# A change to a kernel

A Trainium2 kernel in raw Bass. Each change is traced through the code before it is run; then its result is given, and at the end why.

## The inputs

From the reference program:

~~~python
kernel_name = 'mk_conv_preact_d2_conv_nchw384_r4_f1eb52'
~~~

The reference program's inputs, by name, type and shape:

~~~text
x: float32 [32, 96, 56, 56]
L0_conv_weight: float32 [96, 1, 31, 31]
L0_conv_bias_term: float32 [96]
L1_conv_ln1_s: float32 [96]
L1_conv_ln1_b: float32 [96]
L1_conv_wq: float32 [96, 96]
L1_conv_bq: float32 [96]
L1_conv_wk: float32 [96, 96]
L1_conv_bk: float32 [96]
L1_conv_wv: float32 [96, 96]
L1_conv_bv: float32 [96]
L1_conv_wo: float32 [96, 96]
L1_conv_bo: float32 [96]
L1_conv_ln2_s: float32 [96]
L1_conv_ln2_b: float32 [96]
L1_conv_w1: float32 [96, 384]
L1_conv_b1: float32 [384]
L1_conv_w2: float32 [384, 96]
L1_conv_b2: float32 [96]
~~~

## The kernel

This version passes the check below. Parts that the changes do not touch are left out, as marked.

~~~python
from contextlib import ExitStack
import numpy as np
import concourse.bass as bass
from concourse import mybir
F32 = mybir.dt.float32
ALU = mybir.AluOpType
ACT = mybir.ActivationFunctionType
AX = mybir.AxisListType
P = 128
BATCH, C, HW = 32, 96, 56
NPIX = HW * HW
KS, PAD = 31, 15
GROUPS, GC = 32, 3
BR, BC = 16, 8
NYB, NXB = 4, 7
ROWS_LAST = HW - (NYB - 1) * BR
STRIPE = BR * HW
STRIPE_LAST = ROWS_LAST * HW
PITCH = KS + BC
WROWS = KS + 2 * BR
WLEN = WROWS * PITCH + 2 * BC
TLEN = (3 * BR - 1) * PITCH + 5 * BC
WIN, NWIN = 7, 8
SHIFT = 3
TOK = WIN * WIN
NT = NWIN * TOK
HEADS, DH, MLP = 12, 8, 384
QG, HPG = 2, 6
QR = P // QG
GRP = HPG * DH
NM = MLP // P
PAIRS = NWIN // 2
WS = 64
XW = HW + SHIFT
VA = DH + 1
CONST = {}
# ... lines 37 to 41 left out
NCONST = _n
# ... lines 43 to 45 left out
    def put(name, a):
        lo, hi = CONST[name]
        t[:a.shape[0], lo:hi] = a
# ... lines 49 to 57 left out
def conv_pass(nc, x, weight, conv_bias, const, wpad, x1, gn2):
    B = 4
    NIT = GROUPS // B
    XR = 4
    with ExitStack() as ctx:
        def sb(name, shape):
            return ctx.enter_context(nc.sbuf_tensor(name, shape, F32))
        def sem(name):
            return ctx.enter_context(nc.semaphore(name))
        cst = sb("a_const", [P, NCONST])
        xin = sb("xin", [P, XR, GC, STRIPE])
        xn = sb("xn", [P, 2, GC, NXB, BR * BC])
        x1t = sb("x1t", [P, 2, GC, STRIPE])
        blocks = sb("blocks", [P, 2, NXB, (NYB + 2) * BATCH])
        toep = sb("toep", [P, 3, TLEN])
        junk = sb("junk", [P, GC, STRIPE])
        sums = sb("sums", [P, 2, 2])
        mom = sb("mom", [P, 2, 4])
        aff = sb("aff", [P, 2, 2])
# ... lines 77 to 80 left out
        eps = sb("a_eps", [P, 1])
        wst = sb("wst", [C, KS * KS])
        wpd = sb("wpd", [C, WLEN])
        ps_conv = ctx.enter_context(nc.psum_tensor("ps_conv", [P, 4, 512], F32))
        ps_tr = ctx.enter_context(nc.psum_tensor("ps_tr", [P, 4, 512], F32))
        x_loaded = [sem(f"x_loaded{r}") for r in range(XR)]
        t_loaded = [sem(f"t_loaded{r}") for r in range(3)]
        x1_stored = [sem(f"x1_stored{r}") for r in range(2)]
        const_loaded, w_loaded, w_padded, wpad_stored = (sem(n) for n in ("const_loaded", "w_loaded", "w_padded",
                                                                          "wpad_stored"))
        zeroed, eps_set, xn_zeroed = sem("zeroed"), sem("eps_set"), sem("xn_zeroed")
        var_tmp, fin_w = sem("var_tmp"), sem("fin_w")
        summed = sem("summed")
        sums_done, moments, var_done, log_done, std_done, affine = (sem(n) for n in (
            "sums_done", "moments", "var_done", "log_done", "std_done", "affine"))
        normed, tin_ps, tin_done, conv_ps, x1_done, x1_cleared, sums1_done = (sem(n) for n in (
# ... lines 97 to 99 left out
        def cc(name, rows=P):
            lo, hi = CONST[name]
            return cst[0:rows, lo:hi]
        def steps(eng, step):
            for s in range(B):
                step(0, s)
            with eng.Fori(1, NIT, 1) as i:
                for s in range(B):
                    step(i, s)
            for s in range(2):
                step(NIT, s)
        def ok(i, k, n):
            if isinstance(i, int):
                return 0 <= n * i + k < n * NIT
            return True
        def dram_rows(t, ch, last):
            src = t[:, bass.ds(ch, 1), :, :].rearrange("b c h w -> b (c h w)")
            if last:
                return src[:, (NYB - 1) * STRIPE:]
            return src[:, 0:(NYB - 1) * STRIPE].rearrange("b (y s) -> y b s", y=NYB - 1)
        def settled(pool):
            pool.nop(nofuse=True)
        block = ctx.enter_context(nc.Block())
        @block.sync
        def _(sp):
            sp.dma_start(cst[:, :], const).then_inc(const_loaded, 16)
            sp.dma_start(biasb[:, :], conv_bias.rearrange("(a c) -> a c", a=1).broadcast_to((P, C))).then_inc(
                const_loaded, 16)
            sp.dma_start(wst[:, :], weight.rearrange("c a h w -> c (a h w)")).then_inc(w_loaded, 16)
            sp.wait_ge(w_padded, 1)
            sp.dma_start(wpad, wpd[:, :]).then_inc(wpad_stored, 16)
            sp.wait_ge(wpad_stored, 16)
            def step(i, s):
                if ok(i, s, B):
                    if not isinstance(i, int) or i:
                        sp.wait_ge(x1_done, 3 * (B * i + s) - 3 * XR + 3)
                    for ch in range(GC):
                        c = GC * (B * i + s) + ch
                        sp.dma_start(xin[0:96, s, ch, :], dram_rows(x, c, False)).then_inc(x_loaded[s], 16)
                        sp.dma_start(xin[96:P, s, ch, 0:STRIPE_LAST], dram_rows(x, c, True)).then_inc(
                            x_loaded[s], 16)
                if ok(i, s - 1, B):
                    for ch in range(GC):
                        c = GC * (B * i + s - 1) + ch
                        if not (isinstance(i, int) and c < 3):
                            sp.wait_ge(conv_ps, c - 2)
                        src = wpad[bass.ds(c, 1), :]
                        src = bass.AP(src.tensor, src.offset, [[PITCH, BR], [1, BC], [1, TLEN]])
                        sp.dma_start(toep[:, ch, 0:TLEN], src).then_inc(t_loaded[ch], 16)
            steps(sp, step)
        @block.gpsimd
        def _(pool):
            pool.memset(wpd[:, :], 0.0).then_inc(zeroed, 1)
            for r in range(2):
                for e in (0, NYB + 1):
                    ins = pool.memset(blocks[:, r, :, e * BATCH:(e + 1) * BATCH], 0.0)
            ins.then_inc(xn_zeroed, 1)
            pool.wait_ge(xn_zeroed, 1)
            pool.memset(xin[96:P, :, :, STRIPE_LAST:], 0.0)
            pool.memset(xn[96:P, :, :, :, ROWS_LAST * BC:], 0.0).then_inc(xn_zeroed, 1)
            def step(i, s):
                if ok(i, s, B):
                    g = B * i + s
                    pool.wait_ge(affine, g + 1)
                    if not (isinstance(i, int) and g < 2):
                        pool.wait_ge(tin_ps, 3 * g - 3)
                    settled(pool)
                    for ch in range(GC):
                        for r, n in ((slice(0, 96), BR), (slice(96, P), ROWS_LAST)):
                            src = xin[r, s, ch, 0:n * HW].rearrange("p (y b c) -> p y b c", y=n, b=NXB)
                            dst = xn[r, s % 2, ch, :, 0:n * BC].rearrange("p b (y c) -> p y b c", y=n)
                            ins = pool.tensor_scalar(dst, src, aff[r, s % 2, 0:1], aff[r, s % 2, 1:2], ALU.mult,
                                                     ALU.add)
                    ins.then_inc(normed, 1)
                if ok(i, s - 2, B):
                    g = B * i + s - 2
                    pool.wait_ge(x1_done, 3 * g + 3)
                    settled(pool)
                    pool.memset(x1t[96:P, s % 2, :, STRIPE_LAST:], 0.0).then_inc(x1_cleared, 1)
                    for ch in range(GC):
                        c = GC * g + ch
                        pool.dma_start(dram_rows(x1, c, False), x1t[0:96, s % 2, ch, :]).then_inc(
                            x1_stored[s % 2], 16)
                        pool.dma_start(dram_rows(x1, c, True), x1t[96:P, s % 2, ch, 0:STRIPE_LAST]).then_inc(
                            x1_stored[s % 2], 16)
            steps(pool, step)
            for r in range(2):
                pool.wait_ge(x1_stored[r], 96 * (GROUPS // 2))
        @block.scalar
        def _(act):
            act.wait_ge(xn_zeroed, 2)
            act.wait_ge(eps_set, 1)
            def stats(i, before, src, dst, done):
                if not isinstance(i, int) or before:
                    act.wait_ge(summed, before)
                act.activation(junk[:, :, :], src, ACT.Copy, accum_out=dst[0]).then_inc(summed, 1)
                act.wait_ge(summed, before + 1)
                act.activation(junk[:, :, :], src, ACT.Square, accum_out=dst[1]).then_inc(summed, 1)
                act.wait_ge(summed, before + 2)
                act.nop().then_inc(done, 1)
            def groups_before(i, s, off):
                n = B * i + s - off
                return min(max(n, 0), GROUPS) if isinstance(i, int) else n
            def step(i, s):
                g = B * i + s
                if ok(i, s, B):
                    act.wait_ge(x_loaded[s], 96 * (i + 1))
                    if not (isinstance(i, int) and g < 2):
                        act.wait_ge(moments, g - 1)
                    stats(i, 2 * (groups_before(i, s, 0) + groups_before(i, s, 2)), xin[:, s],
                          [sums[:, s % 2, q:q + 1] for q in range(2)], sums_done)
                if ok(i, s, B):
                    act.wait_ge(var_done, g + 1)
                    act.activation(mom[:, s % 2, 3:4], mom[:, s % 2, 2:3], ACT.Ln, bias=eps[:, :]).then_inc(
                        log_done, 1)
                    act.wait_ge(log_done, g + 1)
                    act.activation(aff[:, s % 2, 0:1], mom[:, s % 2, 3:4], ACT.Exp, scale=-0.5).then_inc(
                        std_done, 1)
                if ok(i, s - 2, B):
                    act.wait_ge(x1_cleared, g - 1)
                    stats(i, 2 * (groups_before(i, s, -1) + groups_before(i, s, 2)), x1t[:, s % 2],
                          [sums1[:, q, bass.ds(g - 2, 1)] for q in range(2)], sums1_done)
            steps(act, step)
            act.wait_ge(fin_v, 2)
            act.activation(mom1[:, 3, :], mom1[:, 2, :], ACT.Ln, bias=eps[0:C, :]).then_inc(fin_a, 1)
            act.wait_ge(fin_a, 1)
            act.activation(gn2[:, 0, :], mom1[:, 3, :], ACT.Exp, scale=-0.5).then_inc(fin_a, 1)
        @block.vector
        def _(dve):
# ... lines 229 to 234 left out
            def step(i, s):
                g = B * i + s
                for ch in range(GC):
                    k = GC * (s - 1) + ch
                    c = GC * (g - 1) + ch
                    if ch == 1 and ok(i, s, B):
                        pm = ps_tr[:, 2 + s % 2, 0:2]
                        m = mom[:, s % 2]
                        dve.wait_ge(moments, g + 1)
# ... lines 244 to 250 left out
                        dve.tensor_tensor(m[:, 2:3], m[:, 2:3], m[:, 1:2], ALU.add).then_inc(var_done, 1)
                        dve.wait_ge(std_done, g + 1)
                        dve.scalar_tensor_tensor(aff[:, s % 2, 1:2], m[:, 0:1], -1.0, aff[:, s % 2, 0:1], ALU.mult,
                                                 ALU.mult).then_inc(affine, 1)
                    if ok(i, k + 1, GC * B):
                        par = (k + 1) % 2
                        dve.wait_ge(tin_ps, c + 2)
                        if not (isinstance(i, int) and c + 1 < 2):
                            dve.wait_ge(conv_ps, c)
                        dve.tensor_copy(
                            blocks[:, par, :, BATCH:(NYB + 1) * BATCH],
                            ps_tr[:, 0:2, :].rearrange("p a (b n) -> p (a b) n", n=P)[:, 0:NXB]).then_inc(tin_done, 1)
                    if ok(i, k, GC * B):
                        gs = s - 1
                        if ch == 0 and not (isinstance(i, int) and B * i + gs < 2):
# ... lines 266 to 294 left out
        def _(pe):
            pe.wait_ge(const_loaded, 32)
            def step(i, s):
                g = B * i + s
                for ch in range(GC):
                    k = GC * (s - 1) + ch
                    c = GC * (g - 1) + ch
                    if ok(i, k + 1, GC * B):
                        ch1, gs = (ch + 1) % GC, s - 1 if ch < GC - 1 else s
                        if ch1 == 0:
                            pe.wait_ge(normed, B * i + gs + 1)
                        if not (isinstance(i, int) and c + 1 < 1):
                            pe.wait_ge(tin_done, c + 1)
                        for b in range(NXB):
                            ins = pe.transpose(ps_tr[:, b // 4, (b % 4) * P:(b % 4 + 1) * P], xn[:, gs % 2, ch1, b, :],
                                               cc("ident"))
                        ins.then_inc(tin_ps, 1)
                    if ok(i, k, GC * B):
                        par = k % 2
                        t_turn = B * i + s - 1
                        pe.wait_ge(t_loaded[ch], 16 * (t_turn + 1))
                        pe.wait_ge(tin_done, c + 1)
                        if not (isinstance(i, int) and c < 2):
                            pe.wait_ge(x1_done, c - 1)
                        for dy in (0, -1, 1):
                            for b in range(NXB):
                                x0, x1e = max(0, BC * (b - 2)), min(HW, BC * (b + 3))
                                last = dy == 1 and b == NXB - 1
                                for h in range(2):
                                    y0 = max(BR // 2 * h, 1 if dy == 1 else 0)
                                    y1 = min(BR // 2 * (h + 1), BR - 1 if dy == -1 else BR)
                                    out = ps_conv[:, 2 * par + h, 0:STRIPE // 2].rearrange("p (y x) -> p y x", x=HW)
                                    ins = pe.matmul(
                                        out[:, y0 - BR // 2 * h:y1 - BR // 2 * h, x0:x1e],
                                        blocks[:, par, b, BATCH * (1 + dy):BATCH * (1 + dy) + P],
                                        toeplitz(toep[:, ch, :], dy, b, y0, y1, x0, x1e),
                                        start=(dy == 0 and b == 0), stop=last, skip_group_check=True)
                        ins.then_inc(conv_ps, 1)
                    if ch == 0 and ok(i, s, B):
                        pe.wait_ge(sums_done, g + 1)
                        if not (isinstance(i, int) and g < 2):
                            pe.wait_ge(var_done, g - 1)
                        pe.matmul(ps_tr[:, 2 + s % 2, 0:2], cc("samebatch"), sums[:, s % 2, :],
                                  start=True, stop=True).then_inc(moments, 1)
            steps(pe, step)
            pe.wait_ge(fin_v, 1)
            for q in range(2):
                ins = pe.matmul(ps_tr[0:C, 0, q * BATCH:(q + 1) * BATCH], sums1c[:, q, :], cc("batchsum"), start=True,
                                stop=True)
            ins.then_inc(fin_p, 1)
def toeplitz(t, dy, b, y0, y1, x0, x1):
    off = PITCH * (2 * BR - 1 + BR * dy - y0) + BC * b + 3 * BC - 1 - x0
    return bass.AP(t.tensor, t.offset + off, [t.ap[0], [-PITCH, y1 - y0], [-1, x1 - x0]])
def window_pass(nc, x1, out, prm, const, gn2):
    B = NWIN
    LOAD, QKV, ATT, PROJ, MLPS = range(5)
    with ExitStack() as ctx:
        def sb(name, shape):
            return ctx.enter_context(nc.sbuf_tensor("b_" + name, shape, F32))
        def sem(name):
            return ctx.enter_context(nc.semaphore(name))
        cst = sb("const", [P, NCONST])
        wraw = sb("wraw", [C, 3, C])
        woraw = sb("woraw", [C, C])
# ... lines 359 to 364 left out
        cols = sb("cols", [P, 16])
        LN1S, LN1B, LN2S, LN2B, BV, BO, B2, BQ, BK, B1, EPS, BVT = 0, 1, 2, 3, 4, 5, 6, 7, 8, 9, 12, 13
        xs = sb("xs", [C, B, WIN, XW])
        t0 = sb("t0", [C, B, NT])
        gnc = sb("gnc", [C, 2])
        sq = sb("sq", [C, NT])
# ... lines 371 to 384 left out
        ot = sb("ot", [C, PAIRS, 2, TOK])
        t1 = sb("t1", [C, 2, NT])
# ... lines 387 to 389 left out
        ps_s = ctx.enter_context(nc.psum_tensor("ps_s", [P, QG, 512], F32))
        ps_t = ctx.enter_context(nc.psum_tensor("ps_t", [P, 2, 512], F32))
        ps_pv = ctx.enter_context(nc.psum_tensor("ps_pv", [P, 512], F32))
        ps_xc = ctx.enter_context(nc.psum_tensor("ps_xc", [P, 512], F32))
        ps_ring = [ctx.enter_context(nc.psum_tensor(f"ps_ring{r}", [P, 512], F32)) for r in range(2)]
# ... lines 395 to 400 left out
        S = {n: sem("b_" + n) for n in names}
        def cc(name, rows=P):
            lo, hi = CONST[name]
            return cst[0:rows, lo:hi]
        def strip(i, s, off):
            n = B * i + s - off
            if isinstance(i, int) and not 0 <= n < BATCH * B:
                return None
            return n
        def steps(eng, step):
            for s in range(B):
                step(0, s)
            with eng.Fori(1, BATCH, 1) as i:
                for s in range(B):
                    step(i, s)
            for s in range(MLPS):
                step(BATCH, s)
        def after(eng, i, name, count):
            if not isinstance(i, int) or count > 0:
                eng.wait_ge(S[name], count)
        USES = [("w1a", MLPS, "gelu_done", 3, 1), ("w1b", MLPS, "gelu_done", 3, 2), ("w1c", MLPS, "gelu_done", 3, 3),
                ("var1", QKV, "lg1", 1, 1), ("ot", PROJ, "ot_done", 1, 1), ("q", QKV, "q_done", 1, 1),
                ("k", QKV, "k_done", 1, 1), ("wo", PROJ, "t1_done", 1, 1), ("v", QKV, "v_done", 1, 1),
                ("w2", MLPS, "y_done", 1, 1), ("var2", PROJ, "lg2", 1, 1)]
        NU = len(USES)
        def bank(s, use):
            u = [x[0] for x in USES].index(use)
            return ps_ring[(NU * s + u) % 2]
        def wait_bank(pe, i, s, use):
            u = NU * s + [x[0] for x in USES].index(use) - 2
            while True:
                _, off, name, per, nth = USES[u % NU]
                n = strip(i, u // NU, off)
                if n is not None:
                    pe.wait_ge(S[name], per * n + nth)
                    return
                u -= 2
                if isinstance(i, int) and B * i + u // NU < 0:
                    return
        def tokens(t):
            return t[:, :, SHIFT:SHIFT + HW].rearrange("c y (w x) -> c w y x", x=WIN)
        def windows(t):
            return t.rearrange("c (w y x) -> c w y x", y=WIN, x=WIN)
        def rows(t, img, sl):
            r0 = SHIFT + WIN * sl
            parts = [(0, r0, min(WIN, HW - r0))]
            if r0 + WIN > HW:
                parts.append((HW - r0, 0, r0 + WIN - HW))
            im = t[bass.ds(img, 1), :, :, :].rearrange("b c h w -> c (b h) w")
            return [(d, n, im[:, r:r + n, :]) for d, r, n in parts]
        def settled(pool):
            pool.nop(nofuse=True)
        NPAR = 21
        block = ctx.enter_context(nc.Block())
        @block.sync
        def _(sp):
            def load(dst, src):
                sp.dma_start(dst, src).then_inc(S["par_loaded"], 16)
                count[0] += 1
            count = [0]
            sp.wait_ge(S["zeroed_v"], 1)
            load(cst[:, :], const)
            for j, n in enumerate(("wq", "wk", "wv")):
                load(wraw[:, j, :], prm[n])
            load(woraw[:, :], prm["wo"])
            load(w1raw[:, :], prm["w1"])
            load(w2[:, :, :], prm["w2"].rearrange("(m p) n -> p m n", p=P))
            for j, n in ((LN1S, "ln1_s"), (LN1B, "ln1_b"), (LN2S, "ln2_s"), (LN2B, "ln2_b"), (BV, "bv"), (BO, "bo"),
                         (B2, "b2")):
                load(cols[0:C, j:j + 1], prm[n].rearrange("(c a) -> c a", a=1))
            for j, n in ((BQ, "bq"), (BK, "bk")):
                for g in range(QG):
                    load(cols[QR * g:QR * g + GRP, j:j + 1],
                         prm[n].rearrange("(g c a) -> g c a", g=QG, a=1)[g])
            for m in range(NM):
                load(cols[:, B1 + m:B1 + m + 1], prm["b1"].rearrange("(m p a) -> m p a", p=P, a=1)[m])
            assert count[0] == NPAR, count
            def step(i, s):
                n = strip(i, s, LOAD)
                if n is not None:
                    after(sp, i, "out_done", n - B + 1)
                    for d, cnt, src in rows(x1, i, s):
                        sp.dma_start(xs[:, s, d:d + cnt, 0:HW], src).then_inc(x_loaded[s], 16)
                n = strip(i, s, MLPS)
                if n is not None:
                    sp.wait_ge(S["out_done"], n + 1)
                    sl = (s - MLPS) % B
                    for d, cnt, dst in rows(out, i + (s - MLPS) // B, sl):
                        sp.dma_start(dst, outs[:, sl % 2, d:d + cnt, 0:HW]).then_inc(stored[sl % 2], 16)
            steps(sp, step)
            sp.wait_ge(stored[0], 16 * BATCH * 4)
            sp.wait_ge(stored[1], 16 * BATCH * 5)
# ... lines 493 to 537 left out
        def _(act):
# ... lines 539 to 541 left out
            def inv_std(n, var, var_ready, lg_done, r_done):
                act.wait_ge(S[var_ready], n + 1)
                act.activation(lg[:, :], var[0:C, 0:NT], ACT.Ln, bias=cols[0:C, EPS:EPS + 1]).then_inc(S[lg_done], 1)
                act.wait_ge(S[lg_done], n + 1)
                return act.activation(rstd[:, :], lg[:, :], ACT.Exp, scale=-0.5).then_inc(S[r_done], 1)
            def turned(i, m, p):
                if m is None:
                    return
                act.wait_ge(S["t_ps"], PAIRS * m + p + 1)
                after(act, i, "pv_ps", PAIRS * m + p - 1)
                act.activation(pt[:, p % 2, :, :, 0:TOK],
                               ps_t[:, :, :].rearrange("k a (b w t) -> k (a b) w t", b=4, w=2)[:, 0:HEADS // 2, :, 0:TOK],
                               ACT.Copy).then_inc(S["pt_done"], 1)
            def exps(i, m, p):
                if m is None:
                    return
                act.wait_ge(S["sub_done"], PAIRS * m + p + 1)
                after(act, i, "t_ps", PAIRS * m + p - 1)
                act.activation(probs[:, p % 2, :, 0:TOK], ss[:, p % 2, :, :], ACT.Exp,
                               scale=float(DH) ** -0.5).then_inc(S["exp_done"], 1)
            def step(i, s):
                qkv, att, proj, mlps = (strip(i, s, x) for x in (QKV, ATT, PROJ, MLPS))
                if qkv is not None:
                    act.wait_ge(S["xc1"], qkv + 1)
                    after(act, i, "var2", qkv - (PROJ - QKV))
                    act.activation(sq[:, :], ps_xc[0:C, 0:NT], ACT.Square).then_inc(S["sq1"], 1)
                turned(i, proj, PAIRS - 1)
                exps(i, att, 0)
                if mlps is not None:
                    for m, use in enumerate(("w1a", "w1b", "w1c")):
                        act.wait_ge(S["w1_ps"], NM * mlps + m + 1)
                        if m == 0:
                            after(act, i, "w2_ps", mlps)
                        if m == NM - 1:
                            turned(i, att, 0)
                        act.activation(mid[:, m, :], bank(s, use)[:, 0:NT], ACT.Gelu_apprx_tanh,
                                       bias=cols[:, B1 + m:B1 + m + 1]).then_inc(S["gelu_done"], 1)
                    act.preload_act_table_set("natural_log_exp_and_others")
                if qkv is not None:
                    after(act, i, "h2_done", qkv - (PROJ - QKV))
                    inv_std(qkv, bank(s, "var1"), "var1", "lg1", "rstd1")
                if mlps is None:
                    turned(i, att, 0)
                exps(i, att, 1)
                turned(i, att, 1)
                exps(i, att, 2)
                if qkv is not None:
                    act.wait_ge(S["k_ps"], qkv + 1)
                    after(act, i, "kd_done", qkv)
                    act.activation(k[:, :, :], bank(s, "k")[:, 0:NT].rearrange("p (w t) -> p w t", t=TOK),
                                   ACT.Identity, bias=cols[:, BK:BK + 1]).then_inc(S["k_done"], 1)
                turned(i, att, 2)
                exps(i, att, 3)
                if proj is not None:
                    act.wait_ge(S["xc2"], proj + 1)
                    act.wait_ge(S["var1"], qkv + 1 if qkv is not None else BATCH * B)
                    act.activation(sq[:, :], ps_xc[0:C, 0:NT], ACT.Square).then_inc(S["sq2"], 1)
                    act.wait_ge(S["h1_done"], qkv + 1 if qkv is not None else BATCH * B)
                    inv_std(proj, bank(s, "var2"), "var2", "lg2", "rstd2")
            steps(act, step)
        @block.vector
        def _(dve):
            dve.memset(wqkraw[:, :, :], 0.0)
            dve.memset(cols[:, :], 0.0).then_inc(S["zeroed_v"], 1)
            dve.wait_ge(S["par_loaded"], 16 * NPAR)
            dve.memset(cols[:, EPS:EPS + 1], 1e-6)
# ... lines 608 to 629 left out
            def shift_scores(i, m, p):
                if m is None:
                    return
                scores = ps_s[:, :, 0:HPG * TOK].rearrange("q g (j t) -> q g j t", j=HPG)
                dve.wait_ge(S["s_ps"], PAIRS * m + p + 1)
                dve.tensor_reduce(mx[:, p % 2, :].rearrange("q (g j) -> q g j", g=QG), scores, AX.X,
                                  ALU.max).then_inc(S["mx_done"], 1)
                dve.wait_ge(S["mx_done"], PAIRS * m + p + 1)
                after(dve, i, "exp_done", PAIRS * m + p - 1)
                dve.tensor_tensor(ss[:, p % 2, :, :].rearrange("q (g j) t -> q g j t", g=QG), scores,
                                  mx[:, p % 2, :].rearrange("q (g j) -> q g j", g=QG).unsqueeze(3).broadcast_to(
                                      (P, QG, HPG, TOK)), ALU.subtract).then_inc(S["sub_done"], 1)
            def step(i, s):
# ... lines 643 to 654 left out
                if proj is not None:
                    dve.wait_ge(S["ot_ps"], proj + 1)
                    after(dve, i, "wo_ps", proj)
                    dve.tensor_copy(ot[:, :, :, :], bank(s, "ot")[0:C, :].rearrange("c (p w t) -> c p w t", p=PAIRS, w=2)[
                        :, :, :, 0:TOK]).then_inc(S["ot_done"], 1)
                if qkv is not None:
                    dve.wait_ge(S["rstd1"], qkv + 1)
                    after(dve, i, "v_ps", qkv)
                    dve.tensor_tensor(h1[:, :], ps_xc[0:C, 0:NT], rstd[:, :], ALU.mult).then_inc(S["h1_done"], 1)
                shift_scores(i, att, 2)
                if qkv is not None:
                    dve.wait_ge(S["q_ps"], qkv + 1)
                    after(dve, i, "s_ps", PAIRS * (qkv - 1))
                    dve.tensor_scalar(q[:, (s - QKV) % 2, :, 0:TOK],
                                      bank(s, "q")[:, 0:NT].rearrange("p (w t) -> p w t", t=TOK),
                                      cols[:, BQ:BQ + 1], None, ALU.add).then_inc(S["q_done"], 1)
                if proj is not None:
                    dve.wait_ge(S["wo_ps"], proj + 1)
                    after(dve, i, "y_done", proj - 1)
                    dve.scalar_tensor_tensor(t1[:, (s - PROJ) % 2, :], bank(s, "wo")[0:C, 0:NT], cols[0:C, BO:BO + 1],
                                             t0[:, (s - PROJ) % B, :], ALU.add, ALU.add).then_inc(S["t1_done"], 1)
                shift_scores(i, att, 3)
                if qkv is not None:
                    sl = (s - QKV) % 2
                    dve.wait_ge(S["k_done"], qkv + 1)
                    after(dve, i, "s_ps", PAIRS * (qkv - 1))
                    for j in range(HPG):
# ... lines 682 to 703 left out
        def _(pe):
# ... lines 705 to 718 left out
            def product(i, s, use, w, src, rows, done):
                wait_bank(pe, i, s, use)
                pe.matmul(bank(s, use)[0:rows, 0:NT], w, src, start=True, stop=True).then_inc(S[done], 1)
            def scores(i, s, m, p):
                if m is None:
                    return
                if p == 0:
                    for name in ("q_done", "kd_done"):
                        pe.wait_ge(S[name], m + 1)
                after(pe, i, "sub_done", PAIRS * m + p)
                pe.nop(nofuse=True)
                for g in range(QG):
                    r = slice(QR * g, QR * g + QR)
                    for w in range(2):
                        ins = pe.matmul(ps_s[WS * w:WS * w + WS, g, 0:HPG * TOK], q[r, (s - ATT) % 2, 2 * p + w, :],
                                        kd[r, (s - ATT) % 2, 2 * p + w, :, :].rearrange("p j t -> p (j t)"),
                                        start=True, stop=True)
                ins.then_inc(S["s_ps"], 1)
            def turn(i, m, p):
                if m is None:
                    return
                pe.wait_ge(S["exp_done"], PAIRS * m + p + 1)
                after(pe, i, "pt_done", PAIRS * m + p)
                for h in range(HEADS // 2):
                    ins = pe.transpose(ps_t[:, h // 4, (h % 4) * P:(h % 4 + 1) * P],
                                       probs[:, p % 2, 2 * h:2 * h + 2, :].rearrange("q h t -> q (h t)"), cc("ident"))
                ins.then_inc(S["t_ps"], 1)
            def times_v(i, par, m, p):
                if m is None:
                    return
                if p == 0:
                    pe.wait_ge(S["v_done"], m + 1)
                    after(pe, i, "o_done", m)
                pe.wait_ge(S["pt_done"], PAIRS * m + p + 1)
                for h in range(HEADS // 2):
                    for w in range(2):
                        col = (p * HEADS + 2 * h) * VA
                        ins = pe.matmul(ps_pv[WS * w:WS * w + WS, col:col + 2 * VA], pt[:, p % 2, h, w, :],
                                        vd[:, par, 2 * p + w, h, :, :].rearrange("k a d -> k (a d)"), start=True,
                                        stop=True, skip_group_check=True)
                ins.then_inc(S["pv_ps"], 1)
            def step(i, s):
# ... lines 761 to 768 left out
                if mlps is not None:
                    pe.wait_ge(S["h2_done"], mlps + 1)
                    product(i, s, "w1a", w1[:, 0:P], h2[:, :], P, "w1_ps")
                    product(i, s, "w1b", w1[:, P:2 * P], h2[:, :], P, "w1_ps")
                times_v(i, (s - PROJ) % 2, proj, PAIRS - 1)
                scores(i, s, att, 1)
                turn(i, att, 0)
                if mlps is not None:
                    product(i, s, "w1c", w1[:, 2 * P:3 * P], h2[:, :], P, "w1_ps")
                if qkv is not None:
                    pe.wait_ge(S["sq1"], qkv + 1)
                    product(i, s, "var1", cc("average", C), sq[:, :], C, "var1")
                if proj is not None:
                    pe.wait_ge(S["o_done"], proj + 1)
                    wait_bank(pe, i, s, "ot")
                    for p in range(PAIRS):
                        ins = pe.transpose(bank(s, "ot")[0:C, p * P:(p + 1) * P], o[:, p, :], cc("ident"))
                    ins.then_inc(S["ot_ps"], 1)
                times_v(i, (s - ATT) % 2, att, 0)
                scores(i, s, att, 2)
                turn(i, att, 1)
                if qkv is not None:
                    pe.wait_ge(S["h1_done"], qkv + 1)
                    product(i, s, "q", wqk[:, 0, :], h1[:, :], P, "q_ps")
                    product(i, s, "k", wqk[:, 1, :], h1[:, :], P, "k_ps")
                if proj is not None:
                    pe.wait_ge(S["ot_done"], proj + 1)
                    product(i, s, "wo", woraw[:, :], ot[:, :, :, :].rearrange("c p w t -> c (p w t)"), C, "wo_ps")
                times_v(i, (s - ATT) % 2, att, 1)
                scores(i, s, att, 3)
                turn(i, att, 2)
                if qkv is not None:
                    wait_bank(pe, i, s, "v")
                    for w in range(NWIN):
                        for a in range(2):
                            ins = pe.matmul(bank(s, "v")[WS * a:WS * a + TOK, w * C // 2:(w + 1) * C // 2],
                                            h1[:, w * TOK:(w + 1) * TOK], wv[:, a, :], start=True, stop=True,
                                            skip_group_check=True)
                    ins.then_inc(S["v_ps"], 1)
                if proj is not None:
                    pe.wait_ge(S["t1_done"], proj + 1)
                    pe.wait_ge(S["h1_done"], qkv + 1 if qkv is not None else BATCH * B)
                    pe.matmul(ps_xc[0:C, 0:NT], cc("center", C), t1[:, (s - PROJ) % 2, :], start=True,
                              stop=True).then_inc(S["xc2"], 1)
                if mlps is not None:
                    wait_bank(pe, i, s, "w2")
                    for m in range(NM):
                        pe.wait_ge(S["gelu_done"], NM * mlps + m + 1)
                        ins = pe.matmul(bank(s, "w2")[0:C, 0:NT], w2[:, m, :], mid[:, m, :], start=(m == 0),
                                        stop=(m == NM - 1))
                    ins.then_inc(S["w2_ps"], 1)
                times_v(i, (s - ATT) % 2, att, 2)
                if proj is not None:
                    pe.wait_ge(S["sq2"], proj + 1)
                    product(i, s, "var2", cc("average", C), sq[:, :], C, "var2")
            steps(pe, step)
PARAMS = ("ln1_s", "ln1_b", "wq", "bq", "wk", "bk", "wv", "bv", "wo", "bo", "ln2_s", "ln2_b", "w1", "b1", "w2", "b2")
def build(nc, x, weight, conv_bias, prm, const, out):
    wpad = nc.dram_tensor("filters_padded", [C, WLEN], F32, kind="Internal").ap()
    x1 = nc.dram_tensor("x1_scratch", [BATCH, C, HW, HW], F32, kind="Internal").ap()
    with nc.sbuf_tensor("gn2", [C, 2, BATCH], F32) as gn2:
        conv_pass(nc, x, weight, conv_bias, const, wpad, x1, gn2)
        window_pass(nc, x1, out, prm, const, gn2)
def kernel(**inputs):
# ... lines 833 to 836 left out
    def given(name, a):
        arrays[name] = np.ascontiguousarray(a)
        return nc.dram_tensor(name, arrays[name].shape, F32, kind="ExternalInput").ap()
# ... lines 840 to 844 left out
    out = nc.dram_tensor("out", (BATCH, C, HW, HW), F32, kind="ExternalOutput").ap()
# ... lines 846 to 848 left out
~~~

## The check

Each version is built for the chip and then run in the instruction-level simulator with its race detector on. The run must end, and the outputs must be finite and agree with the reference within bounds. A version can fail by a data race, a semaphore race, a deadlock, NaN or inf, wrong values, a read of memory that it has not written, or a refusal by the build. The simulator fills memory that was never written with NaN and refuses most reads of bytes that still belong to an earlier tile. The race detector takes semaphore waits and drains, with what follows from them, as order. Queue order serves between TensorE's matmuls and transposes, except in the row-tile case below; on another engine it does not order a compute instruction's write after an earlier compute instruction's read, whatever the distance. It also counts as data races, when nothing orders them, two engines on one PSUM bank and 32-partition quadrant, reads included; two matmuls from different row tiles of one tiling mode into one bank and quadrant; and two Pool instructions in which different Q7 cores both read or both write the same 16 partitions, the cores being counted from each operand's start partition. A wait on an engine's compute instruction covers its earlier compute instructions. Most reads of SBUF or PSUM bytes last written under another tensor's name are refused, padding included.

## Change 1, to the kernel above

~~~diff
--- before.py
+++ after.py
@@ -3,6 +3,7 @@
 import concourse.bass as bass
 from concourse import mybir
 F32 = mybir.dt.float32
+F32R = mybir.dt.float32r
 ALU = mybir.AluOpType
 ACT = mybir.ActivationFunctionType
 AX = mybir.AxisListType
@@ -60,16 +61,19 @@
     NIT = GROUPS // B
     XR = 4
     with ExitStack() as ctx:
-        def sb(name, shape):
-            return ctx.enter_context(nc.sbuf_tensor(name, shape, F32))
+        def sb(name, shape, dtype=F32):
+            return ctx.enter_context(nc.sbuf_tensor(name, shape, dtype))
         def sem(name):
             return ctx.enter_context(nc.semaphore(name))
         cst = sb("a_const", [P, NCONST])
         xin = sb("xin", [P, XR, GC, STRIPE])
         xn = sb("xn", [P, 2, GC, NXB, BR * BC])
         x1t = sb("x1t", [P, 2, GC, STRIPE])
-        blocks = sb("blocks", [P, 2, NXB, (NYB + 2) * BATCH])
+        blocks_hi = sb("blocks_hi", [P, 2, NXB, (NYB + 2) * BATCH], F32R)
+        blocks_lo = sb("blocks_lo", [P, 2, NXB, (NYB + 2) * BATCH], F32R)
         toep = sb("toep", [P, 3, TLEN])
+        toep_hi = sb("toep_hi", [P, 2, TLEN], F32R)
+        toep_lo = sb("toep_lo", [P, 2, TLEN], F32R)
         junk = sb("junk", [P, GC, STRIPE])
         sums = sb("sums", [P, 2, 2])
         mom = sb("mom", [P, 2, 4])
@@ -90,7 +94,7 @@
                                                                           "wpad_stored"))
         zeroed, eps_set, xn_zeroed = sem("zeroed"), sem("eps_set"), sem("xn_zeroed")
         var_tmp, fin_w = sem("var_tmp"), sem("fin_w")
-        summed = sem("summed")
+        summed, t_high, t_split, tin_high = (sem(n) for n in ("summed", "t_high", "t_split", "tin_high"))
         sums_done, moments, var_done, log_done, std_done, affine = (sem(n) for n in (
             "sums_done", "moments", "var_done", "log_done", "std_done", "affine"))
         normed, tin_ps, tin_done, conv_ps, x1_done, x1_cleared, sums1_done = (sem(n) for n in (
@@ -142,7 +146,7 @@
                     for ch in range(GC):
                         c = GC * (B * i + s - 1) + ch
                         if not (isinstance(i, int) and c < 3):
-                            sp.wait_ge(conv_ps, c - 2)
+                            sp.wait_ge(t_split, c - 2)
                         src = wpad[bass.ds(c, 1), :]
                         src = bass.AP(src.tensor, src.offset, [[PITCH, BR], [1, BC], [1, TLEN]])
                         sp.dma_start(toep[:, ch, 0:TLEN], src).then_inc(t_loaded[ch], 16)
@@ -150,9 +154,10 @@
         @block.gpsimd
         def _(pool):
             pool.memset(wpd[:, :], 0.0).then_inc(zeroed, 1)
-            for r in range(2):
-                for e in (0, NYB + 1):
-                    ins = pool.memset(blocks[:, r, :, e * BATCH:(e + 1) * BATCH], 0.0)
+            for t in (blocks_hi, blocks_lo):
+                for r in range(2):
+                    for e in (0, NYB + 1):
+                        ins = pool.memset(t[:, r, :, e * BATCH:(e + 1) * BATCH].bitcast(F32), 0.0)
             ins.then_inc(xn_zeroed, 1)
             pool.wait_ge(xn_zeroed, 1)
             pool.memset(xin[96:P, :, :, STRIPE_LAST:], 0.0)
@@ -215,6 +220,21 @@
                     act.wait_ge(log_done, g + 1)
                     act.activation(aff[:, s % 2, 0:1], mom[:, s % 2, 3:4], ACT.Exp, scale=-0.5).then_inc(
                         std_done, 1)
+                for ch in range(GC):
+                    k = GC * (s - 1) + ch
+                    c = GC * (g - 1) + ch
+                    if ok(i, k, GC * B):
+                        act.wait_ge(t_loaded[ch], 16 * g)
+                        if not (isinstance(i, int) and c < 2):
+                            act.wait_ge(conv_ps, c - 1)
+                        act.activation(toep_hi[:, k % 2, :], toep[:, ch, :], ACT.Copy).then_inc(t_high, 1)
+                    if ok(i, k + 1, GC * B):
+                        act.wait_ge(tin_ps, c + 2)
+                        if not (isinstance(i, int) and c + 1 < 2):
+                            act.wait_ge(conv_ps, c)
+                        act.activation(blocks_hi[:, (k + 1) % 2, :, BATCH:(NYB + 1) * BATCH],
+                                       ps_tr[:, 0:2, :].rearrange("p a (b n) -> p (a b) n", n=P)[:, 0:NXB],
+                                       ACT.Copy).then_inc(tin_high, 1)
                 if ok(i, s - 2, B):
                     act.wait_ge(x1_cleared, g - 1)
                     stats(i, 2 * (groups_before(i, s, -1) + groups_before(i, s, 2)), x1t[:, s % 2],
@@ -237,6 +257,10 @@
                 for ch in range(GC):
                     k = GC * (s - 1) + ch
                     c = GC * (g - 1) + ch
+                    if ok(i, k, GC * B):
+                        dve.wait_ge(t_high, c + 1)
+                        dve.tensor_tensor(toep_lo[:, k % 2, :], toep[:, ch, :], toep_hi[:, k % 2, :],
+                                          ALU.subtract).then_inc(t_split, 1)
                     if ch == 1 and ok(i, s, B):
                         pm = ps_tr[:, 2 + s % 2, 0:2]
                         m = mom[:, s % 2]
@@ -254,12 +278,11 @@
                                                  ALU.mult).then_inc(affine, 1)
                     if ok(i, k + 1, GC * B):
                         par = (k + 1) % 2
-                        dve.wait_ge(tin_ps, c + 2)
-                        if not (isinstance(i, int) and c + 1 < 2):
-                            dve.wait_ge(conv_ps, c)
-                        dve.tensor_copy(
-                            blocks[:, par, :, BATCH:(NYB + 1) * BATCH],
-                            ps_tr[:, 0:2, :].rearrange("p a (b n) -> p (a b) n", n=P)[:, 0:NXB]).then_inc(tin_done, 1)
+                        dve.wait_ge(tin_high, c + 2)
+                        dve.tensor_tensor(
+                            blocks_lo[:, par, :, BATCH:(NYB + 1) * BATCH],
+                            ps_tr[:, 0:2, :].rearrange("p a (b n) -> p (a b) n", n=P)[:, 0:NXB],
+                            blocks_hi[:, par, :, BATCH:(NYB + 1) * BATCH], ALU.subtract).then_inc(tin_done, 1)
                     if ok(i, k, GC * B):
                         gs = s - 1
                         if ch == 0 and not (isinstance(i, int) and B * i + gs < 2):
@@ -311,8 +334,7 @@
                         ins.then_inc(tin_ps, 1)
                     if ok(i, k, GC * B):
                         par = k % 2
-                        t_turn = B * i + s - 1
-                        pe.wait_ge(t_loaded[ch], 16 * (t_turn + 1))
+                        pe.wait_ge(t_split, c + 1)
                         pe.wait_ge(tin_done, c + 1)
                         if not (isinstance(i, int) and c < 2):
                             pe.wait_ge(x1_done, c - 1)
@@ -320,15 +342,19 @@
                             for b in range(NXB):
                                 x0, x1e = max(0, BC * (b - 2)), min(HW, BC * (b + 3))
                                 last = dy == 1 and b == NXB - 1
-                                for h in range(2):
-                                    y0 = max(BR // 2 * h, 1 if dy == 1 else 0)
-                                    y1 = min(BR // 2 * (h + 1), BR - 1 if dy == -1 else BR)
-                                    out = ps_conv[:, 2 * par + h, 0:STRIPE // 2].rearrange("p (y x) -> p y x", x=HW)
-                                    ins = pe.matmul(
-                                        out[:, y0 - BR // 2 * h:y1 - BR // 2 * h, x0:x1e],
-                                        blocks[:, par, b, BATCH * (1 + dy):BATCH * (1 + dy) + P],
-                                        toeplitz(toep[:, ch, :], dy, b, y0, y1, x0, x1e),
-                                        start=(dy == 0 and b == 0), stop=last, skip_group_check=True)
+                                pixels = slice(BATCH * (1 + dy), BATCH * (1 + dy) + P)
+                                for data, taps in ((blocks_hi, toep_hi), (blocks_hi, toep_lo), (blocks_lo, toep_hi)):
+                                    for h in range(2):
+                                        y0 = max(BR // 2 * h, 1 if dy == 1 else 0)
+                                        y1 = min(BR // 2 * (h + 1), BR - 1 if dy == -1 else BR)
+                                        out = ps_conv[:, 2 * par + h, 0:STRIPE // 2].rearrange("p (y x) -> p y x",
+                                                                                              x=HW)
+                                        ins = pe.matmul(
+                                            out[:, y0 - BR // 2 * h:y1 - BR // 2 * h, x0:x1e],
+                                            data[:, par, b, pixels],
+                                            toeplitz(taps[:, par, :], dy, b, y0, y1, x0, x1e),
+                                            start=(dy == 0 and b == 0 and data is blocks_hi and taps is toep_hi),
+                                            stop=last, skip_group_check=True)
                         ins.then_inc(conv_ps, 1)
                     if ch == 0 and ok(i, s, B):
                         pe.wait_ge(sums_done, g + 1)
@@ -419,8 +445,8 @@
             if not isinstance(i, int) or count > 0:
                 eng.wait_ge(S[name], count)
         USES = [("w1a", MLPS, "gelu_done", 3, 1), ("w1b", MLPS, "gelu_done", 3, 2), ("w1c", MLPS, "gelu_done", 3, 3),
-                ("var1", QKV, "lg1", 1, 1), ("ot", PROJ, "ot_done", 1, 1), ("q", QKV, "q_done", 1, 1),
-                ("k", QKV, "k_done", 1, 1), ("wo", PROJ, "t1_done", 1, 1), ("v", QKV, "v_done", 1, 1),
+                ("var1", QKV, "lg1", 1, 1), ("ot", PROJ, "ot_done", 1, 1), ("wo", PROJ, "t1_done", 1, 1),
+                ("q", QKV, "q_done", 1, 1), ("k", QKV, "k_done", 1, 1), ("v", QKV, "v_done", 1, 1),
                 ("w2", MLPS, "y_done", 1, 1), ("var2", PROJ, "lg2", 1, 1)]
         NU = len(USES)
         def bank(s, use):
@@ -559,29 +585,28 @@
                 after(act, i, "t_ps", PAIRS * m + p - 1)
                 act.activation(probs[:, p % 2, :, 0:TOK], ss[:, p % 2, :, :], ACT.Exp,
                                scale=float(DH) ** -0.5).then_inc(S["exp_done"], 1)
+            def square(n, src, done):
+                act.wait_ge(S[src], n + 1)
+                return act.activation(sq[:, :], ps_xc[0:C, 0:NT], ACT.Square).then_inc(S[done], 1)
             def step(i, s):
                 qkv, att, proj, mlps = (strip(i, s, x) for x in (QKV, ATT, PROJ, MLPS))
-                if qkv is not None:
-                    act.wait_ge(S["xc1"], qkv + 1)
+                turned(i, proj, PAIRS - 1)
+                if qkv is not None:
                     after(act, i, "var2", qkv - (PROJ - QKV))
-                    act.activation(sq[:, :], ps_xc[0:C, 0:NT], ACT.Square).then_inc(S["sq1"], 1)
-                turned(i, proj, PAIRS - 1)
-                exps(i, att, 0)
+                    square(qkv, "xc1", "sq1")
                 if mlps is not None:
                     for m, use in enumerate(("w1a", "w1b", "w1c")):
                         act.wait_ge(S["w1_ps"], NM * mlps + m + 1)
                         if m == 0:
                             after(act, i, "w2_ps", mlps)
-                        if m == NM - 1:
-                            turned(i, att, 0)
                         act.activation(mid[:, m, :], bank(s, use)[:, 0:NT], ACT.Gelu_apprx_tanh,
                                        bias=cols[:, B1 + m:B1 + m + 1]).then_inc(S["gelu_done"], 1)
                     act.preload_act_table_set("natural_log_exp_and_others")
+                exps(i, att, 0)
                 if qkv is not None:
                     after(act, i, "h2_done", qkv - (PROJ - QKV))
                     inv_std(qkv, bank(s, "var1"), "var1", "lg1", "rstd1")
-                if mlps is None:
-                    turned(i, att, 0)
+                turned(i, att, 0)
                 exps(i, att, 1)
                 turned(i, att, 1)
                 exps(i, att, 2)
@@ -590,14 +615,15 @@
                     after(act, i, "kd_done", qkv)
                     act.activation(k[:, :, :], bank(s, "k")[:, 0:NT].rearrange("p (w t) -> p w t", t=TOK),
                                    ACT.Identity, bias=cols[:, BK:BK + 1]).then_inc(S["k_done"], 1)
+                if proj is not None:
+                    act.wait_ge(S["var1"], qkv + 1 if qkv is not None else BATCH * B)
+                    square(proj, "xc2", "sq2")
                 turned(i, att, 2)
                 exps(i, att, 3)
                 if proj is not None:
-                    act.wait_ge(S["xc2"], proj + 1)
-                    act.wait_ge(S["var1"], qkv + 1 if qkv is not None else BATCH * B)
-                    act.activation(sq[:, :], ps_xc[0:C, 0:NT], ACT.Square).then_inc(S["sq2"], 1)
                     act.wait_ge(S["h1_done"], qkv + 1 if qkv is not None else BATCH * B)
                     inv_std(proj, bank(s, "var2"), "var2", "lg2", "rstd2")
+                    act.preload_act_table_set("gelu_apprx_tanh_and_others")
             steps(act, step)
         @block.vector
         def _(dve):
@@ -661,6 +687,11 @@
                     dve.wait_ge(S["rstd1"], qkv + 1)
                     after(dve, i, "v_ps", qkv)
                     dve.tensor_tensor(h1[:, :], ps_xc[0:C, 0:NT], rstd[:, :], ALU.mult).then_inc(S["h1_done"], 1)
+                if proj is not None:
+                    dve.wait_ge(S["wo_ps"], proj + 1)
+                    after(dve, i, "y_done", proj - 1)
+                    dve.scalar_tensor_tensor(t1[:, (s - PROJ) % 2, :], bank(s, "wo")[0:C, 0:NT], cols[0:C, BO:BO + 1],
+                                             t0[:, (s - PROJ) % B, :], ALU.add, ALU.add).then_inc(S["t1_done"], 1)
                 shift_scores(i, att, 2)
                 if qkv is not None:
                     dve.wait_ge(S["q_ps"], qkv + 1)
@@ -668,11 +699,6 @@
                     dve.tensor_scalar(q[:, (s - QKV) % 2, :, 0:TOK],
                                       bank(s, "q")[:, 0:NT].rearrange("p (w t) -> p w t", t=TOK),
                                       cols[:, BQ:BQ + 1], None, ALU.add).then_inc(S["q_done"], 1)
-                if proj is not None:
-                    dve.wait_ge(S["wo_ps"], proj + 1)
-                    after(dve, i, "y_done", proj - 1)
-                    dve.scalar_tensor_tensor(t1[:, (s - PROJ) % 2, :], bank(s, "wo")[0:C, 0:NT], cols[0:C, BO:BO + 1],
-                                             t0[:, (s - PROJ) % B, :], ALU.add, ALU.add).then_inc(S["t1_done"], 1)
                 shift_scores(i, att, 3)
                 if qkv is not None:
                     sl = (s - QKV) % 2
@@ -771,19 +797,21 @@
                     product(i, s, "w1a", w1[:, 0:P], h2[:, :], P, "w1_ps")
                     product(i, s, "w1b", w1[:, P:2 * P], h2[:, :], P, "w1_ps")
                 times_v(i, (s - PROJ) % 2, proj, PAIRS - 1)
-                scores(i, s, att, 1)
-                turn(i, att, 0)
                 if mlps is not None:
                     product(i, s, "w1c", w1[:, 2 * P:3 * P], h2[:, :], P, "w1_ps")
+                scores(i, s, att, 1)
                 if qkv is not None:
                     pe.wait_ge(S["sq1"], qkv + 1)
                     product(i, s, "var1", cc("average", C), sq[:, :], C, "var1")
+                turn(i, att, 0)
                 if proj is not None:
                     pe.wait_ge(S["o_done"], proj + 1)
                     wait_bank(pe, i, s, "ot")
                     for p in range(PAIRS):
                         ins = pe.transpose(bank(s, "ot")[0:C, p * P:(p + 1) * P], o[:, p, :], cc("ident"))
                     ins.then_inc(S["ot_ps"], 1)
+                    pe.wait_ge(S["ot_done"], proj + 1)
+                    product(i, s, "wo", woraw[:, :], ot[:, :, :, :].rearrange("c p w t -> c (p w t)"), C, "wo_ps")
                 times_v(i, (s - ATT) % 2, att, 0)
                 scores(i, s, att, 2)
                 turn(i, att, 1)
@@ -792,8 +820,10 @@
                     product(i, s, "q", wqk[:, 0, :], h1[:, :], P, "q_ps")
                     product(i, s, "k", wqk[:, 1, :], h1[:, :], P, "k_ps")
                 if proj is not None:
-                    pe.wait_ge(S["ot_done"], proj + 1)
-                    product(i, s, "wo", woraw[:, :], ot[:, :, :, :].rearrange("c p w t -> c (p w t)"), C, "wo_ps")
+                    pe.wait_ge(S["t1_done"], proj + 1)
+                    pe.wait_ge(S["h1_done"], qkv + 1 if qkv is not None else BATCH * B)
+                    pe.matmul(ps_xc[0:C, 0:NT], cc("center", C), t1[:, (s - PROJ) % 2, :], start=True,
+                              stop=True).then_inc(S["xc2"], 1)
                 times_v(i, (s - ATT) % 2, att, 1)
                 scores(i, s, att, 3)
                 turn(i, att, 2)
@@ -805,11 +835,6 @@
                                             h1[:, w * TOK:(w + 1) * TOK], wv[:, a, :], start=True, stop=True,
                                             skip_group_check=True)
                     ins.then_inc(S["v_ps"], 1)
-                if proj is not None:
-                    pe.wait_ge(S["t1_done"], proj + 1)
-                    pe.wait_ge(S["h1_done"], qkv + 1 if qkv is not None else BATCH * B)
-                    pe.matmul(ps_xc[0:C, 0:NT], cc("center", C), t1[:, (s - PROJ) % 2, :], start=True,
-                              stop=True).then_inc(S["xc2"], 1)
                 if mlps is not None:
                     wait_bank(pe, i, s, "w2")
                     for m in range(NM):
@@ -817,10 +842,10 @@
                         ins = pe.matmul(bank(s, "w2")[0:C, 0:NT], w2[:, m, :], mid[:, m, :], start=(m == 0),
                                         stop=(m == NM - 1))
                     ins.then_inc(S["w2_ps"], 1)
-                times_v(i, (s - ATT) % 2, att, 2)
                 if proj is not None:
                     pe.wait_ge(S["sq2"], proj + 1)
                     product(i, s, "var2", cc("average", C), sq[:, :], C, "var2")
+                times_v(i, (s - ATT) % 2, att, 2)
             steps(pe, step)
 PARAMS = ("ln1_s", "ln1_b", "wq", "bq", "wk", "bk", "wv", "bv", "wo", "bo", "ln2_s", "ln2_b", "w1", "b1", "w2", "b2")
 def build(nc, x, weight, conv_bias, prm, const, out):
~~~

### Trace

1. The hunks, in order.
   - A constant `F32R`, and a dtype argument on `sb` in `conv_pass`.
   - `blocks` becomes `blocks_hi`/`blocks_lo`; `toep_hi`/`toep_lo` are new, two slots each, all F32R.
   - New semaphores: `t_high`, `t_split`, `tin_high`.
   - The sync queue reloads `toep` after `t_split` instead of `conv_ps`.
   - Pool zeroes the pad columns of both block tensors through `.bitcast(F32)`.
   - Act gains a `ch` loop writing `toep_hi` and `blocks_hi`, placed after the Ln/Exp of the group.
   - DVE gains the `toep_lo` subtraction at the head of each `ch`, and `tensor_copy` becomes a subtraction into `blocks_lo`.
   - PE waits `t_split` and issues three products per (dy, b, h).
   - `window_pass`: `USES` reordered with "wo" before "q"; Act, DVE and PE steps reordered to match; a Gelu table preload added.

2. Space. TLEN = 47*39+40 = 1873 and STRIPE = 896. Per partition: `xin` 43008, `xn` 21504, `x1t` 21504, two block tensors 2*10752 = 21504, `toep` 22476, two split tensors 2*14984 = 29968, `junk` 10752, `wst` 3844, `wpd` 2473*4 = 9892. The sum is 184452 bytes, before the constants and small tensors, some of which are in left-out lines. The Trainium skill's SBUF page gives about 208 KiB usable, 212992 bytes. About 28 KB remains, so space is not the likely fault.

3. Sync hunk. Does the reload of `toep[:, ch]` come after both readers of the old filter? Slot ch held channel c-3. Its readers are now Act's Copy and DVE's subtract. `sp.wait_ge(t_split, c - 2)` covers the subtract of channel c-3, and that subtract followed `dve.wait_ge(t_high, c + 1)` on its own channel, so the Copy is covered too. PE no longer reads `toep`. Closed.

4. Pool hunk. The pads at e = 0 and e = 5 of both parities of both tensors get zeros under their own names. `ins` is the last of eight memsets, and a wait on it covers the earlier ones. Act's opening `act.wait_ge(xn_zeroed, 2)` stands before all its writes, and PE's first convolution matmul follows through `tin_done`. Every matmul column 0:192 of a block is written first.

5. Act and DVE of `conv_pass`, first trips. Each queue stops at an unmet wait, so the waits are laid out in issue order.
   - i = 0, s = 0, g = 0, Act: `x_loaded[0]` reaches 96, stats run, `sums_done` = 1. Then `act.wait_ge(var_done, g + 1)` asks for 1.
   - DVE at s = 0: at ch = 0, k = -3, so the new `ok(i, k, GC * B)` is false, and k+1 = -2 is false too. At ch = 1, `moments` reaches 1 from PE and `var_done` becomes 1.
   - Act goes on to Ln and Exp. In its new loop k = -3, -2, -1 are all refused; only ch = 2 has k+1 = 0, so `blocks_hi` for channel 0 is made and `tin_high` = 1. `t_high` is still 0.
   - DVE finishes group 0 with `affine` = 1, Pool normalises, PE transposes channel 0, and DVE at ch = 2 takes `tin_high` 1 and posts `tin_done` 1. The first step completes.

6. i = 0, s = 1, g = 1.
   - Act: stats of group 1, with no `moments` wait since g < 2, then `sums_done` = 2. Next in its queue is `act.wait_ge(var_done, g + 1)`, that is 2. The new `ch` loop, with the first `t_high` increment (k = 0, c = 0), stands after that wait and after the Ln and Exp.
   - PE: at ch = 0 it transposes channel 1 after `tin_done` 1. Its channel 0 convolution then waits `t_split` >= 1. The moments matmul for g = 1 stands after that convolution in the same ch = 0 pass.
   - DVE: at ch = 0, k = 0, so the new block runs first: `dve.wait_ge(t_high, c + 1)` asks for 1.

7. Does anything give `t_high` = 1 or `var_done` = 2 from elsewhere? `t_high` is incremented in one printed place, `act.activation(toep_hi[...]).then_inc(t_high, 1)`, behind Act's wait for `var_done` 2. `var_done` is incremented on the `tensor_tensor` under `if ch == 1 and ok(i, s, B)`, which follows the whole ch = 0 pass on DVE. Lines 244 to 250 are left out, but they lie inside that ch == 1 branch and cannot run earlier. Lines 229 to 234, before the DVE step, are left out as well. The count of one per group agrees with PE's `pe.wait_ge(var_done, g - 1)` guard for reusing the two `ps_tr` moment banks.

   Act therefore waits for DVE's ch = 1 of group 1, while DVE waits at ch = 0 of group 1 for Act's filter copy.

8. A second edge of the same ring. Even without DVE's own wait, `var_done` 2 needs `moments` 2, whose matmul PE issues after the channel 0 convolution. That needs `t_split` 1, hence the DVE subtract, hence `t_high` 1, hence Act past `var_done` 2. The old PE wait was on `t_loaded`, a DMA that depended on none of this, so the passing order had no such ring. The new Act loop sits too late in the step for both paths.

   No schedule avoids it: all counts are static, and step (0, 1) precedes the `Fori`.

9. Remaining conv hunks, briefly. `toep_hi` slot reuse: Act waits `conv_ps` c-1, so channel c-2 has finished reading. `toep_lo` follows through `t_high`. `blocks_lo` follows `tin_high`, which follows Act's `conv_ps` c wait. Act and DVE both read `ps_tr` banks 0 and 1, but `tin_high` orders them. `start` is true only for the first product of each h bank, at dy 0, b 0, hi by hi, covering columns 0:24, and it clears that bank's bits; later columns overwrite and then accumulate, as the PSUM page of the Trainium skill describes. The subtraction has one PSUM input. Whether the builder takes F32R in every place is not decided by the printed lines.

10. `window_pass`, briefly. The PE order is w1a, w1b, w1c, var1, ot, wo, q, k, v, w2, var2, which equals the new `USES`. "wo" waits for the bank of var1 (`lg1`), and Act's inv_std comes before its `turned(i, att, 0)`. DVE makes t1 after h1, and PE issues wo before waiting for h1. xc2 waits h1_done, so `ps_xc` is free. Act's `square(proj, ...)` needs xc2, which PE issues before `turn(i, att, 2)`. No ring shows here; parts of the PE and DVE steps are left out.

11. Weighing. Build legality of float32r is a small uncertainty and would come earlier. The circular wait at i = 0, s = 1 between Act (`var_done` 2), DVE (`t_high` 1) and PE (`t_split` 1) is certain on every schedule and precedes any output. The forecast is that the run stops with these queues waiting on each other.

Verdict before the run: it deadlocks (chance of passing: 3 in 100).

### Result

The version deadlocked.

~~~text
DeadlockException: Deadlock detected!
simulate(): machine quiescent with 23 timeline(s) still parked — deadlock:
  core 0 I-1189: parked on SemWait { wait: SyncWait { sync_type: semaphore, id: 119, ant_name: Some("t_high"), wait_mode: sem_ge_imm, wait_value: Some(1), wait_reg: None }, receive_overhead_ns: 7 }
  core 0 I-1583: parked on SemWait { wait: SyncWait { sync_type: semaphore, id: 120, ant_name: Some("t_split"), wait_mode: sem_ge_imm, wait_value: Some(1), wait_reg: None }, receive_overhead_ns: 12 }
  core 0 I-393: parked on SemWait { wait: SyncWait { sync_type: semaphore, id: 127, ant_name: Some("affine"), wait_mode: sem_ge_imm, wait_value: Some(2), wait_reg: None }, receive_overhead_ns: 8 }
[cut]
~~~

## Trying a fix

Steps 6 to 8 found it: the messages park DVE on `t_high` 1 and PE on `t_split` 1, with Pool on `affine` 2 downstream. Act must issue both channel 0 copies and channel 1's filter copy before `var_done`, but Exp before channel 2's, which needs `normed`.

~~~diff
--- before.py
+++ after.py
@@ -214,11 +214,4 @@
                     stats(i, 2 * (groups_before(i, s, 0) + groups_before(i, s, 2)), xin[:, s],
                           [sums[:, s % 2, q:q + 1] for q in range(2)], sums_done)
-                if ok(i, s, B):
-                    act.wait_ge(var_done, g + 1)
-                    act.activation(mom[:, s % 2, 3:4], mom[:, s % 2, 2:3], ACT.Ln, bias=eps[:, :]).then_inc(
-                        log_done, 1)
-                    act.wait_ge(log_done, g + 1)
-                    act.activation(aff[:, s % 2, 0:1], mom[:, s % 2, 3:4], ACT.Exp, scale=-0.5).then_inc(
-                        std_done, 1)
                 for ch in range(GC):
                     k = GC * (s - 1) + ch
@@ -229,4 +222,11 @@
                             act.wait_ge(conv_ps, c - 1)
                         act.activation(toep_hi[:, k % 2, :], toep[:, ch, :], ACT.Copy).then_inc(t_high, 1)
+                    if ch == 1 and ok(i, s, B):
+                        act.wait_ge(var_done, g + 1)
+                        act.activation(mom[:, s % 2, 3:4], mom[:, s % 2, 2:3], ACT.Ln, bias=eps[:, :]).then_inc(
+                            log_done, 1)
+                        act.wait_ge(log_done, g + 1)
+                        act.activation(aff[:, s % 2, 0:1], mom[:, s % 2, 3:4], ACT.Exp, scale=-0.5).then_inc(
+                            std_done, 1)
                     if ok(i, k + 1, GC * B):
                         act.wait_ge(tin_ps, c + 2)
~~~

Act now follows DVE's order: the filter copy at `ch == 1` precedes `var_done`, and Exp precedes the block copies of channels 1 and 2 of the pass. Every wait then looks back to work already issued, in the first, looped and last steps alike. Counts and space do not change. The remaining risk is a fault the deadlock hid: float32r rounding, a `stop` on three products, or the reordered `window_pass` with its left-out lines. Chance of passing: 85 in 100.

The patched version passed the check.

The run confirms that issuing the copies in DVE's order removes the ring; it was not run on a chip. The patch cures the fault and gives up no part of the change. Ln and Exp now stand behind the copies that DVE takes before `var_done` anyway. The cause's "both channel 0 copies" and "channel 2's" name passes: at step (0, 1) the `ch == 0` block copy is channel 1's, and the one needing `normed` 2 is channel 3's, at `ch == 2`.

## Why change 1 failed

An engine's queue stays parked at an unmet wait, so nothing issued behind that wait can supply what the wait depends on; the printed waits of Act, DVE and PE show the ring that follows. In the first kernel PE waited on `t_loaded`, which for channel 0 needs only a DMA that the sync queue issues after `w_padded` and `wpad_stored`, and Act's work had no part in it. A chip would hang too; the Trainium skill's hang page lists unsatisfiable semaphore waits as a cause.

The trace in hindsight. The forecast was right. Steps 6 and 7 decided it, with step 8 adding the PE path; those three hold. The message's `affine` 2 is not named there but follows from them. The recounted space terms in step 2 do sum to 184452 bytes. Step 7 rested partly on left-out DVE lines, and step 10 on left-out parts of the window pass. The doubt in step 9 about float32r operands is settled for the checker: the patched version keeps those operands, and keeps the reordered window pass unchanged. No second fault showed.

To carry over. When a new producer is inserted into an in-order engine queue, list the waits already ahead of it and check that none needs, through the consumer's queue or any other, the very count that the producer gives; run the first step in which both are active.
